# A change to a kernel

A Trainium2 kernel in raw Bass. Each change is traced through the code before it is run; then its result is given, and at the end why.

## The inputs

From the reference program:

~~~python
kernel_name = 'mk_early_fusion_d1_tok_img768_r4_0e612b'
~~~

The reference program's inputs, by name, type and shape:

~~~text
x: float32 [32, 3, 224, 224]
txt: float32 [32, 77, 192]
L0_tok_W: float32 [192, 3, 16, 16]
L0_tok_b: float32 [192]
L0_attn_dw_w: float32 [192, 1, 9]
L0_attn_pw_w: float32 [12, 16, 16]
L0_attn_pw_b: float32 [192]
L0_attn_ak_w: float32 [12, 9, 16]
L0_attn_ak_b: float32 [108]
L0_attn_pt_w: float32 [192, 192]
L0_attn_pt_b: float32 [192]
L0_ffn_Wg: float32 [192, 8]
L0_ffn_W1: float32 [8, 192, 1024]
L0_ffn_W2: float32 [8, 512, 192]
~~~

## The kernel

This version passes the check below. Parts that the changes do not touch are left out, as marked.

~~~python
import numpy as np
import concourse.bass as bass
from concourse import mybir
from contextlib import ExitStack
B, CIN, IMG, PATCH = 32, 3, 224, 16
GRID = IMG // PATCH
CURVE = 16
TI, TT, D = CURVE * CURVE, 77, 192
L = TI + TT
KC = CIN * PATCH * PATCH // 128
H, IPG, K = 12, 16, 9
PAD = (K - 1) // 2
# ... lines 13 to 15 left out
E, TOPK, HID = 8, 2, 512
CAP = int(1.2 * B * L / E)
SLOT_TILE, CHUNK = 640, 128
HALF = SLOT_TILE // 2
TPE = -(-TOPK * CAP // SLOT_TILE)
CAPE = TPE * SLOT_TILE
CAPK = CAPE // TOPK
MIX, MIXP = CAPK // SLOT_TILE, CAPK % SLOT_TILE * CHUNK // SLOT_TILE
NS = E * CAPE
N = B * L
EPS = 1e-5
NPAIR = B // 2
CT = [128, 128, TT]
ROW = 2 * D + H * K
SEG, R = 16, 21
LROWS = SEG * R + 2 * PAD
GIMG = 128 // SEG
NG = B // GIMG
RL = L - (SEG - 1) * R
SLICES = [(0, 8), (8, 16), (16, R)]
NSL = len(SLICES)
WIDE = max(b - a for a, b in SLICES)
LOWN = SLICES[-1][1] - SLICES[-1][0]
BIG = 1e30
NIT = NG + 1
LOB, LOA, META = D, D + D2, 2 * D
XW = META + 8
WSCALE = 64.0
def build(nc, x, txt, wpatch, tokb, dw, pw, pwb, akA, akB, akb, ptA, ptB, ptb, wg, wgpair, W1, W2,
          ident, lower, revrank, valid, slotbase, tokid, out):
    fp32, fp16, i32, u16 = mybir.dt.float32, mybir.dt.float16, mybir.dt.int32, mybir.dt.uint16
    ALU, ACT, AX = mybir.AluOpType, mybir.ActivationFunctionType, mybir.AxisListType
    rows = nc.dram_tensor("token_rows", (B, LROWS, ROW), fp32, kind="Internal").ap()
    xslots = nc.dram_tensor("expert_inputs", (NS, XW), u16, kind="Internal").ap()
    def wait(eng, sem, value):
        if isinstance(value, int) and value <= 0:
            return
        eng.wait_ge(sem, value)
# ... lines 54 to 56 left out
    with top:
# ... lines 58 to 60 left out
                    lambda n: stack.enter_context(nc.semaphore(n)))
# ... lines 62 to 75 stand in the diff
            idn = sb("identity", [128, 128])
# ... lines 77 to 94 left out
            mv = sb("mean_var", [128, 6, 2])
# ... lines 96 to 103 stand in the diff
            akb_sb = sb("akb_sb", [128, H * K])
            kmax = sb("kmax", [128, R * H])
# ... lines 106 to 112 stand in the diff
            tmp21 = sb("tmp21", [128, 2, R])
            xTr = [sb(f"xTr{n}", [128, 3 * 128]) for n in range(2)]
            wgA, wgP, wgC = sb("wgA", [128, E]), sb("wgP", [128, 2 * E]), sb("wgC", [128, E])
            low_sb, ones = sb("lower_sb", [128, 128]), sb("ones", [128, TOPK * E * R])
            rev, val, tid = sb("rev", [128, R * E]), sb("val", [128, R]), sb("token_numbers", [128, R])
# ... lines 118 to 127 left out
            gap, ex, w12 = sb("gap", [128, R]), sb("ex", [128, R]), sb("w12", [128, TOPK, R])
# ... lines 129 to 135 stand in the diff
            first_loaded = sem("first_loaded")
            const_loaded = sem("const_loaded")
            zeroed = sem("zeroed")
            empty_set = sem("empty_set")
            margins_done = sem("margins_done")
            fill_done = sem("fill_done")
# ... lines 142 to 145 left out
            h_ready = sem("h_ready")
# ... lines 147 to 154 stand in the diff
            qT_done = sem("qT_done")
            key_ready = sem("key_ready")
            ca_done = sem("ca_done")
# ... lines 158 to 162 left out
            hg_loaded = sem("hg_loaded")
            step = sem("vector_step")
            sc_ready, sc_exp = sem("sc_ready"), sem("sc_exp")
# ... lines 166 to 172 stand in the diff
            tr_ready, tr_evac, lg_ready, lg_read = sem("tr_ready"), sem("tr_evac"), sem("lg_ready"), sem("lg_read")
            routed = sem("routed")
            gap_ready, ex_ready = sem("gap_ready"), sem("ex_ready")
            cnt_ready, pre_ready, pre_read = sem("cnt_ready"), sem("pre_ready"), sem("pre_read")
            idx_ready, scattered, rows_sent = sem("idx_ready"), sem("scattered"), sem("rows_sent")
            h_stored = [sem(f"h_stored{s}") for s in range(NSL)]
            block = st.enter_context(nc.Block())
            CONSTS = [(idn[:, :], ident), (wp_sb[:, :, :], wpatch), (tokb_sb[:, :], tokb), (dw_sb[:, :, :], dw),
# ... lines 181 to 183 left out
                      (rev[:, :], revrank), (val[:, :], valid), (sbase[:, :], slotbase), (tid[:, :], tokid)]
# ... lines 185 to 202 stand in the diff
            def _(sp):
# ... lines 204 to 265 left out
                def body(it):
                    pairs, groups = not first(it, NIT - 1), not first(it)
                    for q in range(PPI):
# ... lines 269 to 282 left out
                        if pairs:
                            store(j, u)
                            if not (first(it, NG - 1) and q >= 2):
                                load_txt(j + 1, u)
# ... lines 287 to 416 stand in the diff
                   .then_inc(margins_done, 16)
                tiles = xslots.rearrange("(e t p j) f -> e p t (j f)", t=TPE, p=CHUNK, e=E)
# ... lines 419 to 429 stand in the diff
                            parts = [(0, 0, D)] if m == 0 else [(2 * 128, 0, 128), (D, 128, D2)]
                            for to, ch, n in parts:
                                last = nc.scalar.activation(
                                    qn[u][:, c, to:to + n], rowb[u][:, c, m, D + ch:D + ch + n], ACT.Identity,
                                    bias=rs[:, 1, 2 * c + m:2 * c + m + 1], scale=rs[:, 0, 2 * c + m:2 * c + m + 1])
                    last.then_inc(qn_ready, 1)
# ... lines 436 to 441 left out
                def scores_out(p, j, u):
                    for c in range(3):
                        act.wait_ge(kern_ready, 3 * p + c + 1)
                        if c == 0:
                            wait(act, row_stored[u], 64 * j)
                        T = CT[c]
                        nc.scalar.copy(rowb[u][0:T, c, :, 2 * D:2 * D + HA * K],
                                       bankN[0:T, 0:2 * HA * K].rearrange("p (m k) -> p m k", m=2))
                        nc.scalar.copy(rowb[u][0:T, c, :, 2 * D + HA * K:ROW],
                                       bankN[0:T, 2 * HA * K:2 * H * K].rearrange("p (m k) -> p m k", m=2))\
                          .then_inc(kern_evac, 1)
# ... lines 453 to 463 stand in the diff
                                                    bias=rs2[:, 1, r:r + 1], scale=rs2[:, 0, r:r + 1])
                    last.then_inc(xn_ready, 1)
                def routing_out(g, lo, hi):
                    for n in range(lo, hi):
                        act.wait_ge(tr_ready, NQ * g + n + 1)
                        if n == 0:
# ... lines 470 to 536 stand in the diff
                        dve.wait_ge(h_ready, 2 * p + c + 1)
                        V.tensor_tensor(rowb[u][:, c, :, D:2 * D],
                                        bankH[c][:, 0:2 * D].rearrange("p (m d) -> p m d", m=2),
                                        tokb_sb[:, :].rearrange("p (m d) -> p m d", m=2), ALU.add)\
                            .then_inc(h_in_rows, 1)
                    dve.wait_ge(txt_loaded[u], 16 * (j + 1))
                    dve.wait_ge(h_in_rows, 2 * p + 2)
                    for c in (2, 0, 1):
                        for m in range(2):
# ... lines 546 to 552 stand in the diff
                    last.then_inc(aggr_done, 1)
                def attend(p, u, t):
                    dve.wait_ge(key_ready, 3 * p + t + 1)
                    wait(dve, kern_ready, 3 * p - 3)
                    V.scalar_tensor_tensor(ca[u][:, t, :], bankK[(u + t) % 2][:, 0:L],
                                           pwb_sb[:, t // 2:t // 2 + 1], qT[u][:, t, PAD:PAD + L],
                                           ALU.add, ALU.mult).then_inc(ca_done, 1)
                    T = CT[t]
                    dve.wait_ge(v_ready, 3 * p + t + 1)
                    V.tensor_tensor(rowb[u][0:T, t, :, 0:D],
                                    bankV[0:T, 0:2 * D].rearrange("p (m d) -> p m d", m=2),
# ... lines 564 to 578 stand in the diff
                    after(g, a)
                    a = done(V.tensor_reduce(kmax[:, :], kb[:, :, :], AX.X, ALU.max))
                    after(g, a)
                    V.tensor_tensor(kb[:, :, :], kb[:, :, :], kmax[:, :].unsqueeze(2).to_broadcast([128, R * H, K]),
                                    ALU.subtract).then_inc(sc_ready, 1)
                def softmax_end(g):
                    dve.wait_ge(sc_exp, g + 1)
                    a = done(V.tensor_reduce(ksum[:, :], kb[:, :, :], AX.X, ALU.add))
                    after(g, a)
                    a = done(V.reciprocal(krec[:, :], ksum[:, :]))
                    after(g, a)
                    V.tensor_tensor(kb[:, :, :], kb[:, :, :], krec[:, :].unsqueeze(2).to_broadcast([128, R * H, K]),
                                    ALU.mult).then_inc(weights_done, 1)
                    dve.wait_ge(weights_done, g + 1)
                def window(g, s):
# ... lines 594 to 596 left out
                    def mult(k):
                        if k >= 2:
                            after(g, added[k - 2])
                        made[k] = done(V.tensor_tensor(
                            prod[k % 2][:, 0:(hi - lo) * D].rearrange("p (a d) -> p a d", d=IPG),
                            vx[:, (lo + k) * D:(hi + k) * D].rearrange("p (a d) -> p a d", d=IPG),
                            kb[:, lo * H:hi * H, k:k + 1].to_broadcast([128, (hi - lo) * H, IPG]), ALU.mult))
                    def add(k):
                        after(g, max(made[k], added.get(k - 1, 0)))
                        added[k] = done(V.tensor_tensor(acc, acc, prod[k % 2][:, 0:(hi - lo) * D], ALU.add))
                    mult(0)
                    yield
                    for k in range(1, K):
                        mult(k)
                        yield
                        if s == 0 and k == 1:
                            dve.wait_ge(hg_loaded, 16 * GIMG * (g + 1))
                        add(k - 1)
                        yield
                    add(K - 1)
# ... lines 617 to 624 stand in the diff
                        if r == SLICES[s][0]:
# ... lines 626 to 632 left out
                def top_two(g):
# ... lines 634 to 658 left out
                    V.tensor_tensor(gap[:, :], m12[:, 1, :], m12[:, 0, :], ALU.subtract).then_inc(gap_ready, 1)
# ... lines 660 to 662 left out
                    after(g, a)
# ... lines 664 to 672 stand in the diff
                    b = done(V.reciprocal(w12[:, 0, :], gap[:, :]))
# ... lines 674 to 698 left out
                    a = done(V.tensor_tensor(keep[:, :, :], keep[:, :, :],
                                             val[:, :].unsqueeze(1).to_broadcast([128, TOPK, R]), ALU.mult))
# ... lines 701 to 714 stand in the diff
                dve.wait_ge(const_loaded, NCONST)
                for t in range(2):
# ... lines 717 to 726 stand in the diff
                    beside = {
# ... lines 728 to 784 stand in the diff
                def patch(p, j, u):
                    pe.wait_ge(x_loaded[u], 16 * (j + 1))
                    for c in range(2):
                        wait(pe, h_in_rows, 2 * p + c - 1)
                        for m in range(2):
                            for kc in range(KC):
                                mm = T_.matmul(bankH[c][:, m * D:(m + 1) * D],
# ... lines 792 to 794 left out
                def transposes(p, u):
                    pe.wait_ge(qn_ready, p + 1)
                    for t in range(3):
                        wait(pe, qT_done, 3 * p + t - 1)
                        for c in range(3):
                            T = CT[c]
# ... lines 801 to 821 left out
                def scores(p, u, c):
# ... lines 823 to 825 left out
                    for t in range(3):
                        mm = T_.matmul(bankN[0:T, t * n:(t + 1) * n], ca[u][:, t, 128 * c:128 * c + T],
                                       (akB_sb if t == 2 else akA_sb)[:, :], start=True, stop=True)
                    mm.then_inc(kern_ready, 1)
                def logits(g, p):
                    pe.wait_ge(qT_done, 3 * p + 3)
                    pe.wait_ge(kern_evac, 3 * p)
                    for n, r in enumerate(PAIRS):
                        have = sum(r + 1 >= hi for _, hi in SLICES) + 1
                        pe.wait_ge(xn_ready, NSL * g + have)
# ... lines 836 to 842 stand in the diff
                        if n:
                            route(g, n - 1)
                        yield
                    route(g, NQ - 1).then_inc(lg_ready, 1)
# ... lines 847 to 857 left out
                def counts_before(g, p):
                    pe.wait_ge(cnt_ready, g + 1)
                    pe.wait_ge(v_evac, 3 * p)
                    T_.matmul(bankV[:, 0:16], low_sb[:, :], cnt[:, :], start=True, stop=True)
                    T_.matmul(bankV[:, 16:32], ones[:, 0:128], cnt[:, :], start=True, stop=True).then_inc(pre_ready, 1)
                ROUNDS = [(1, 3, 5, 7), (), (0, 1, 2, 3, 4, 5, 6, 7)]
                pe.wait_ge(first_loaded, 16 * NFIRST)
                pe.wait_ge(zeroed, 1)
# ... lines 866 to 889 stand in the diff
                        routing = q == 3 and groups
# ... lines 891 to 893 left out
                        router = logits(it - 1, p) if routing else None
# ... lines 895 to 910 left out
                        if routing:
# ... lines 912 to 923 stand in the diff
            NJ, NCH = HID // 128, SLOT_TILE // CHUNK
# ... lines 925 to 929 left out
            NMETA = 5
# ... lines 931 to 968 left out
            def _(sp):
# ... lines 970 to 976 left out
                def body(i):
                    for t in range(BODY):
# ... lines 979 to 985 left out
                        if t % TPE == 1 and not (is_last(i) and ee == 1):
                            e = 2 * i + ee + 1
                            wait(sp, w_high, e)
                            wait(sp, w_low, e)
                            load_w(e)
                load_w(0)
                loop(sp, body)
# ... lines 993 to 999 stand in the diff
                        pool.wait_ge(y_evac, NG2 * (n + 1))
                        if t % TPE == 0:
                            for v2 in range(2):
                                wait(pool, added[v2], adds(v2, i, t))
                        settled(pool)
                        for c in range(NCH):
                            nc.gpsimd.indirect_dma_start(
                                out=out[:, :], out_offset=bass.IndirectOffsetOnAxis(ap=meta[t % NMETA][:, c, 0:1], axis=0),
                                in_=yb[v][:, c, :], in_offset=None, compute_op=ALU.add).then_inc(added[v], 16)
# ... lines 1009 to 1160 left out
                def body(i):
                    for t in range(BODY):
                        if t + 1 < BODY:
                            tr(i, t + 1)
                        elif not is_last(i):
                            tr(i + 1, 0)
                        up(i, t)
                        if t:
                            down(i, t - 1)
                    down(i, BODY - 1)
# ... lines 1171 to 1239 left out
~~~

## The check

Each version is built for the chip and then run in the instruction-level simulator with its race detector on. The run must end, and the outputs must be finite and agree with the reference within bounds. A version can fail by a data race, a semaphore race, a deadlock, NaN or inf, wrong values, a read of memory that it has not written, or a refusal by the build. The simulator fills memory that was never written with NaN and refuses most reads of bytes that still belong to an earlier tile.

## Change 1, to the kernel above

~~~diff
--- before.py
+++ after.py
@@ -62,14 +62,14 @@
         sb, _, sem = allocator(top)
         passed = sem("passed")
         idn16 = sb("identity16", [128, 128], fp16)
-        xrow = sb("slot_rows", [128, R, XW], u16)
-        xrow16 = xrow[:, :, :].bitcast(fp16)
+        xrow = [sb(f"slot_rows{n}", [128, R, XW], u16) for n in range(2)]
+        xrow16 = [x_[:, :, :].bitcast(fp16) for x_ in xrow]
         idx = sb("slots", [128, TOPK, R], i32)
-        def scatter_rows(n, done):
+        def scatter_rows(g, n, done):
             k, r = n // R, n % R
             nc.gpsimd.indirect_dma_start(
                 out=xslots[:, :], out_offset=bass.IndirectOffsetOnAxis(ap=idx[:, k, r:r + 1], axis=0),
-                in_=xrow[:, r, :], in_offset=None, bounds_check=NS - 1, oob_is_err=False).then_inc(done, 16)
+                in_=xrow[g % 2][:, r, :], in_offset=None, bounds_check=NS - 1, oob_is_err=False).then_inc(done, 16)
         st = ExitStack()
         with st:
             sb, pb, sem = allocator(st)
@@ -96,8 +96,6 @@
             rs = sb("rstd", [128, 2, 6])
             tmp6 = sb("tmp6", [128, 2, 6])
             cst = sb("pool_constants", [128, 3, R])
-            zeros = sb("zeros", [128, ROW])
-            empty = [sb(f"empty_slots{v}", [CHUNK, SLOT_TILE // CHUNK, XW], u16) for v in range(2)]
             vx = sb("window_values", [128, (R + 2 * PAD) * D])
             kb = sb("kb", [128, R * H, K])
             hg = sb("hidden_group", [128, R, D])
@@ -106,7 +104,9 @@
             ksum = sb("ksum", [128, R * H])
             krec = sb("krec", [128, R * H])
             prod = [sb(f"prod{n}", [128, WIDE * D]) for n in range(2)]
-            prodP = [empty[v][:, :, :].rearrange("p j f -> p (j f)").bitcast(fp32)[:, 0:LOWN * D] for v in range(2)]
+            zeros = kb[:, :, :].rearrange("p a k -> p (a k)")[:, 0:ROW]
+            EMPTY = SLOT_TILE // CHUNK * XW // 2
+            empty = [prod[v][:, 0:EMPTY].bitcast(u16).rearrange("p (j f) -> p j f", f=XW) for v in range(2)]
             stats2 = sb("stats2", [128, R, 6])
             mv2 = sb("mean_var2", [128, R, 2])
             rs2 = sb("rstd2", [128, 2, R])
@@ -129,7 +129,7 @@
             bankH = [pb(f"bankH{c}") for c in range(2)]
             bankT = [pb(f"bankT{c}") for c in range(2)]
             bankK = [pb(f"bankK{c}") for c in range(2)]
-            bankL = [bankK[0], bankK[1], bankH[0]]
+            bankL = [[bankK[0], bankK[1], bankH[0]], [bankH[1], bankT[0], bankT[1]]]
             prodL = [xb[u][:, 0, 0:SLICES[0][1] * D] for u in range(2)]
             bankV = pb("bankV")
             bankN = pb("bankN")
@@ -147,8 +147,7 @@
             h_in_rows = sem("h_in_rows")
             stats_done = sem("stats_done")
             aggr_done = sem("aggr_done")
-            pool_step = sem("pool_step")
-            pool_step2 = sem("pool_step2")
+            ln_step, ln2_step = sem("ln_step"), sem("ln2_step")
             cst_set = sem("cst_set")
             qn_ready = sem("qn_ready")
             tq_ready = sem("tq_ready")
@@ -166,7 +165,6 @@
             weights_done = sem("weights_done")
             tap_made, tap_summed = sem("tap_made"), sem("tap_summed")
             sum_out = sem("sum_out")
-            pool_sum = sem("pool_sum")
             window_done = sem("window_done")
             aggr2_done = sem("aggr2_done")
             xn_ready, xh_ready, xl_ready = sem("xn_ready"), sem("xh_ready"), sem("xl_ready")
@@ -185,18 +183,22 @@
             NFIRST = 3
             NCONST = 16 * (len(CONSTS) - NFIRST)
             NFILL = 2 * E
-            NPOOL = 4
             PAIRS = [min(2 * n, R - 2) for n in range(-(-R // 2))]
             NQ = len(PAIRS)
+            NLN = 4
             hgf = hg[:, :, :].rearrange("p r d -> p (r d)")
-            LCOLS = [min(512, SLICES[0][1] * D - b * 512) for b in range(len(bankL))]
+            NPE = len(bankL)
+            LCOLS = [min(512, SLICES[0][1] * D - b * 512) for b in range(len(bankL[0]))]
             AFTER = [sum(r + 2 <= hi for r in PAIRS) for hi in [0] + [hi for _, hi in SLICES]]
             NST = GIMG + 1
             GI3 = 2 * (GIMG // 2 - 1)
+            PUT = SLICES[0][1] * D
             NSC = TOPK * R
             PPI = GIMG // 2
             def first(it, n=0):
                 return isinstance(it, int) and it == n
+            def norms(g, s):
+                return NSL * g + ((0, 2, 1)[s] if g == NG - 1 else s)
             def last_pair(it, q):
                 return first(it, NG - 1) and q == PPI - 1
             @block.sync
@@ -287,130 +289,89 @@
                     if pairs:
                         load_vk(it, GI3, GIMG)
                         load_hidden(it)
-                for it in range(2):
+                for it in range(NIT):
                     body(it)
-                with sp.Fori(2, NIT - 2) as it:
-                    body(it)
-                body(NG - 1)
-                body(NIT - 1)
                 for s in range(NSL):
                     sp.wait_ge(h_stored[s], 16 * NST * NG)
             @block.gpsimd
             def _(pool):
                 for k, c in enumerate((-0.5, EPS, -1.0)):
                     nc.gpsimd.memset(cst[:, k, :], c).then_inc(cst_set, 1)
+                pool.wait_ge(cst_set, 3)
                 pool.wait_ge(zeroed, 1)
                 for v in range(2):
-                    nc.gpsimd.iota(empty[v][:, :, :].bitcast(i32)[:, :, META // 2:META // 2 + 1],
+                    nc.gpsimd.iota(prod[v][:, 0:EMPTY].bitcast(i32).rearrange("p (j f) -> p j f", f=XW // 2)[:, :, META // 2:META // 2 + 1],
                                    [[1, SLOT_TILE // CHUNK]], base=N + v * SLOT_TILE,
                                    channel_multiplier=SLOT_TILE // CHUNK).then_inc(empty_set, 1)
-                pool.wait_ge(cst_set, 3)
-                def layer_norm(mean, var, tmp, res, n, sem_, at):
+                def layer_norm(mean, var, tmp, res, n, done, at):
                     TTn = nc.gpsimd.tensor_tensor
-                    TTn(tmp[:, 0, :], var, cst[:, 1, 0:n], ALU.add).then_inc(sem_, 1)
-                    pool.wait_ge(sem_, at + 1)
-                    TTn(res[:, 0, :], tmp[:, 0, :], cst[:, 0, 0:n], ALU.pow).then_inc(sem_, 1)
-                    pool.wait_ge(sem_, at + 2)
-                    TTn(tmp[:, 1, :], mean, res[:, 0, :], ALU.mult).then_inc(sem_, 1)
-                    pool.wait_ge(sem_, at + 3)
-                    TTn(res[:, 1, :], tmp[:, 1, :], cst[:, 2, 0:n], ALU.mult).then_inc(sem_, 1)
+                    TTn(tmp[:, 0, :], var, cst[:, 1, 0:n], ALU.add).then_inc(done, 1)
+                    pool.wait_ge(done, at + 1)
+                    TTn(res[:, 0, :], tmp[:, 0, :], cst[:, 0, 0:n], ALU.pow).then_inc(done, 1)
+                    pool.wait_ge(done, at + 2)
+                    TTn(tmp[:, 1, :], mean, res[:, 0, :], ALU.mult).then_inc(done, 1)
+                    pool.wait_ge(done, at + 3)
+                    TTn(res[:, 1, :], tmp[:, 1, :], cst[:, 2, 0:n], ALU.mult).then_inc(done, 1)
                 def pair_norm(p):
                     pool.wait_ge(aggr_done, p + 1)
                     wait(pool, qn_ready, p)
-                    layer_norm(mv[:, :, 0], mv[:, :, 1], tmp6, rs, 6, pool_step, NPOOL * p)
-                def group_norm(g, s):
-                    ss, n = slice(*SLICES[s]), SLICES[s][1] - SLICES[s][0]
-                    pool.wait_ge(aggr2_done, NSL * g + s + 1)
-                    layer_norm(mv2[:, ss, 0], mv2[:, ss, 1], tmp21[:, :, ss], rs2[:, :, ss], n, pool_step2,
-                               NPOOL * (NSL * g + s))
+                    layer_norm(mv[:, :, 0], mv[:, :, 1], tmp6, rs, 6, ln_step, NLN * p)
+                def slice_norm(g, s):
+                    ss, n = slice(*SLICES[s]), norms(g, s)
+                    pool.wait_ge(aggr2_done, n + 1)
+                    layer_norm(mv2[:, ss, 0], mv2[:, ss, 1], tmp21[:, :, ss], rs2[:, :, ss], SLICES[s][1] - SLICES[s][0],
+                               ln2_step, NLN * n)
                 def low_parts(g, s):
                     ss = slice(*SLICES[s])
                     pool.wait_ge(xh_ready, NSL * g + s + 1)
-                    nc.gpsimd.tensor_tensor(xrow16[:, ss, LOB:LOA], hg[:, ss, 128:D], xrow16[:, ss, 128:D], ALU.subtract)
-                    nc.gpsimd.tensor_tensor(xrow16[:, ss, LOA:META], hg[:, ss, 0:128], xrow16[:, ss, 0:128], ALU.subtract)\
+                    x16 = xrow16[g % 2]
+                    nc.gpsimd.tensor_tensor(x16[:, ss, LOB:LOA], hg[:, ss, 128:D], x16[:, ss, 128:D], ALU.subtract)
+                    nc.gpsimd.tensor_tensor(x16[:, ss, LOA:META], hg[:, ss, 0:128], x16[:, ss, 0:128], ALU.subtract)\
                         .then_inc(xl_ready, 1)
-                def window(g):
-                    lo, hi = SLICES[-1]
-                    acc = hg[:, lo:hi, :].rearrange("p a d -> p (a d)")
-                    at = 2 * K * g
-                    def mult(k):
-                        if k >= 2:
-                            pool.wait_ge(pool_sum, at + 2 * (k - 1) + 1)
-                        nc.gpsimd.tensor_tensor(
-                            prodP[k % 2].rearrange("p (a d) -> p a d", d=IPG),
-                            vx[:, (lo + k) * D:(hi + k) * D].rearrange("p (a d) -> p a d", d=IPG),
-                            kb[:, lo * H:hi * H, k:k + 1].to_broadcast([128, (hi - lo) * H, IPG]), ALU.mult)\
-                            .then_inc(pool_sum, 1)
-                    def add(k):
-                        pool.wait_ge(pool_sum, at + 2 * k + (2 if k < K - 1 else 1))
-                        nc.gpsimd.tensor_tensor(acc, acc, prodP[k % 2], ALU.add).then_inc(pool_sum, 1)
-                    if first(g):
-                        pool.wait_ge(fill_done, 16 * NFILL)
-                    pool.wait_ge(weights_done, g + 1)
-                    mult(0)
-                    pool.wait_ge(hg_loaded, 16 * GIMG * (g + 1))
-                    yield
-                    for k in range(1, K):
-                        mult(k)
-                        yield
-                        add(k - 1)
-                        yield
-                    add(K - 1)
-                    yield
                 def scatter(g, part):
                     if part == 0:
                         pool.wait_ge(idx_ready, g + 1)
                         pool.wait_ge(xl_ready, NSL * g + NSL)
+                        if g == 0:
+                            pool.wait_ge(fill_done, 16 * NFILL)
                         settled(pool)
-                    for n in range(part * NSC // 3, (part + 1) * NSC // 3):
-                        scatter_rows(n, scattered)
-                    if part == 2:
+                    for n in range(part * NSC // PPI, (part + 1) * NSC // PPI):
+                        scatter_rows(g, n, scattered)
+                    if part == PPI - 1:
                         pool.wait_ge(scattered, 16 * NSC * (g + 1))
                         pool.sem_inc(rows_sent, 1)
-                pool.sem_inc(rows_sent, 1)
+                def body(it):
+                    for q in range(PPI):
+                        if not last_pair(it, q):
+                            pair_norm(PPI * it + q + 1)
+                        if it > 1:
+                            scatter(it - 2, q)
+                        if it and q:
+                            slice_norm(it - 1, q - 1)
+                        if it and q == 3:
+                            for s in range(NSL):
+                                low_parts(it - 1, s)
                 pair_norm(0)
-                def body(it):
-                    older = not first(it) and not first(it, 1)
-                    groups, g = not first(it), it - 1
-                    sums = window(g)
-                    def part(n):
-                        for _ in range(n):
-                            next(sums)
-                    for q in range(PPI):
-                        if q == 3 and groups:
-                            for s in (1, 2):
-                                group_norm(g, s)
-                        if not first(it, NIT - 1) and not last_pair(it, q):
-                            pair_norm(PPI * it + q + 1)
-                        if older and q == 0:
-                            scatter(it - 2, 0)
-                            scatter(it - 2, 1)
-                        if older and q == 1:
-                            scatter(it - 2, 2)
-                        if q == 1 and groups:
-                            part(K if first(it, NIT - 1) else 5)
-                            group_norm(g, 0)
-                        if q == 2 and groups:
-                            part(K if first(it, NIT - 1) else 13)
-                        if q == 3 and groups:
-                            for s in range(NSL):
-                                low_parts(g, s)
-                for it in range(2):
+                for it in range(NG):
                     body(it)
-                with pool.Fori(2, NIT - 2) as it:
-                    body(it)
-                body(NG - 1)
-                body(NIT - 1)
+                for q in range(PPI):
+                    scatter(NG - 2, q)
+                slice_norm(NG - 1, 0)
+                low_parts(NG - 1, 0)
+                for s in (2, 1):
+                    slice_norm(NG - 1, s)
+                for s in (1, 2):
+                    low_parts(NG - 1, s)
                 pool.wait_ge(idx_ready, NG)
             @block.scalar
             def _(act):
                 for dst, src in CONSTS[NFIRST:]:
                     act.dma_start(dst, src).then_inc(const_loaded, 16)
                 act.wait_ge(zeroed, 1)
-                act.dma_start(rows[:, 0:PAD, :], zeros[0:B, :].unsqueeze(1).to_broadcast([B, PAD, ROW]))\
+                act.dma_start(rows[:, 0:PAD, :], zeros[0:B].unsqueeze(1).to_broadcast([B, PAD, ROW]))\
                    .then_inc(margins_done, 16)
                 tail = LROWS - PAD - L
-                act.dma_start(rows[:, PAD + L:LROWS, :], zeros[0:B, :].unsqueeze(1).to_broadcast([B, tail, ROW]))\
+                act.dma_start(rows[:, PAD + L:LROWS, :], zeros[0:B].unsqueeze(1).to_broadcast([B, tail, ROW]))\
                    .then_inc(margins_done, 16)
                 act.dma_start(out[N:N + 2 * SLOT_TILE, :].rearrange("(p j) d -> p j d", p=CHUNK),
                               zeros[0:CHUNK, 0:D].unsqueeze(1).to_broadcast([CHUNK, 2 * SLOT_TILE // CHUNK, D]))\
@@ -419,11 +380,11 @@
                 def fill(q):
                     for e in range(E // PPI * q, E // PPI * (q + 1)):
                         for v in range(2):
-                            act.dma_start(tiles[e][:, v::2, :], empty[v][:, :, :].rearrange("p j f -> p (j f)").unsqueeze(1)
+                            act.dma_start(tiles[e][:, v::2, :], prod[v][:, 0:EMPTY].bitcast(u16).unsqueeze(1)
                                           .to_broadcast([CHUNK, (TPE + 1 - v) // 2, SLOT_TILE // CHUNK * XW]))\
                                .then_inc(fill_done, 16)
                 def normalise(p, u):
-                    act.wait_ge(pool_step, NPOOL * (p + 1))
+                    act.wait_ge(ln_step, NLN * (p + 1))
                     wait(act, tq_ready, 3 * p - 3)
                     for c in (0, 1, 2):
                         for m in range(2):
@@ -453,11 +414,11 @@
                 def high_parts(g, s):
                     act.wait_ge(xn_ready, NSL * g + s + 1)
                     if s == 0:
-                        act.wait_ge(rows_sent, g + 1)
+                        wait(act, rows_sent, g - 1)
                     ss = slice(*SLICES[s])
-                    nc.scalar.copy(xrow16[:, ss, 0:D], hg[:, ss, :]).then_inc(xh_ready, 1)
+                    nc.scalar.copy(xrow16[g % 2][:, ss, 0:D], hg[:, ss, :]).then_inc(xh_ready, 1)
                 def normalise_slice(g, s):
-                    act.wait_ge(pool_step2, NPOOL * (NSL * g + s + 1))
+                    act.wait_ge(ln2_step, NLN * (norms(g, s) + 1))
                     act.wait_ge(h_stored[s], 16 * NST * (g + 1))
                     for r in range(*SLICES[s]):
                         last = nc.scalar.activation(hg[:, r, :], hg[:, r, :], ACT.Identity,
@@ -470,67 +431,81 @@
                             wait(act, lg_ready, g)
                         if n > 1:
                             act.wait_ge(routed, (NQ - 1) * g + n - 1)
-                        nc.scalar.copy(xTr[n % 2][:, :], bankT[n % 2][:, 0:384]).then_inc(tr_evac, 1)
+                        nc.scalar.copy(xTr[n % 2][:, :], (bankK if g == NG - 1 else bankT)[n % 2][:, 0:384]).then_inc(tr_evac, 1)
+                def sum_evacuated(s):
+                    act.wait_ge(tap_summed, K * (s + 1))
+                    for b, n in enumerate(LCOLS):
+                        last = nc.scalar.copy(hgf[:, s * PUT + b * 512:s * PUT + b * 512 + n], bankL[s][b][:, 0:n])
+                    last.then_inc(sum_out, 1)
+                def last_group(g):
+                    act.wait_ge(sc_ready, g + 1)
+                    nc.scalar.activation(kb[:, :, :], kb[:, :, :], ACT.Exp).then_inc(sc_exp, 1)
+                    sum_evacuated(0)
+                    normalise_slice(g, 0)
+                    routing_out(g, 0, 2)
+                    high_parts(g, 0)
+                    routing_out(g, 2, AFTER[1])
+                    sum_evacuated(1)
+                    normalise_slice(g, 1)
+                    routing_out(g, AFTER[1], AFTER[2])
+                    normalise_slice(g, 2)
+                    routing_out(g, AFTER[2], NQ)
+                    for s in (1, 2):
+                        high_parts(g, s)
+                    act.wait_ge(gap_ready, g + 1)
+                    nc.scalar.activation(ex[:, :], gap[:, :], ACT.Exp).then_inc(ex_ready, 1)
                 def body(it):
-                    pairs, groups = not first(it, NIT - 1), not first(it)
+                    if it == NIT - 1:
+                        last_group(it - 1)
+                        return
+                    groups = it > 0
                     for q in range(PPI):
                         p, j, u = PPI * it + q, 2 * it + q // 2, q % 2
-                        more = pairs and not last_pair(it, q)
+                        more = not last_pair(it, q)
                         if q == 3 and groups:
-                            for s in (1, 2):
-                                normalise_slice(it - 1, s)
-                                if not pairs:
-                                    routing_out(it - 1, AFTER[s], AFTER[s + 1])
-                            if pairs:
-                                routing_out(it - 1, AFTER[1], NQ)
+                            normalise_slice(it - 1, 2)
+                        if more:
+                            normalise(p + 1, 1 - u)
+                        if q == 3 and groups:
+                            routing_out(it - 1, AFTER[1], NQ)
                             for s in (1, 2):
                                 high_parts(it - 1, s)
-                        if more:
-                            normalise(p + 1, 1 - u)
-                        if first(it):
+                        if it == 0:
                             if q == 0:
                                 act.wait_ge(empty_set, 2)
                             fill(q)
                         if q == 0 and groups:
                             act.wait_ge(sc_ready, it)
                             nc.scalar.activation(kb[:, :, :], kb[:, :, :], ACT.Exp).then_inc(sc_exp, 1)
-                            if not pairs:
-                                act.wait_ge(tap_summed, K)
-                                for b, n in enumerate(LCOLS):
-                                    last = nc.scalar.copy(hgf[:, b * 512:b * 512 + n], bankL[b][:, 0:n])
-                                last.then_inc(sum_out, 1)
                         if more:
                             tiles_out(p + 1, 1 - u)
                         if q == 3 and groups:
                             act.wait_ge(gap_ready, it)
                             nc.scalar.activation(ex[:, :], gap[:, :], ACT.Exp).then_inc(ex_ready, 1)
-                        if pairs:
-                            scores_out(p, j, u)
+                        scores_out(p, j, u)
                         if groups and q == 1:
                             normalise_slice(it - 1, 0)
                             high_parts(it - 1, 0)
                         if groups and q == 2:
+                            normalise_slice(it - 1, 1)
                             routing_out(it - 1, 0, AFTER[1])
                 normalise(0, 0)
                 tiles_out(0, 0)
-                for it in range(2):
+                for it in range(NIT):
                     body(it)
-                with act.Fori(2, NIT - 2) as it:
-                    body(it)
-                body(NG - 1)
-                body(NIT - 1)
             @block.vector
             def _(dve):
                 V = nc.vector
                 for u in range(2):
                     V.memset(qT[u][:, :, :], 0.0)
                     V.memset(rowb[u][:, 2, :, D:2 * D], 0.0)
-                V.memset(xrow[:, :, META:XW], 0)
-                V.memset(empty[0][:, :, :], 0)
-                V.memset(empty[1][:, :, :], 0)
+                for n in range(2):
+                    V.memset(xrow[n][:, :, META:XW], 0)
+                V.memset(empty[0], 0)
+                V.memset(empty[1], 0)
                 V.memset(ones[:, :], 1.0)
                 V.memset(base[:, :], 0.0)
-                V.memset(zeros[:, :], 0.0).then_inc(zeroed, 1)
+                V.memset(zeros, 0.0).then_inc(zeroed, 1)
                 def norm(p, j, u):
                     wait(dve, row_stored[u], 64 * j)
                     for c in range(2):
@@ -546,7 +521,7 @@
                             last = V.bn_stats(stats[:, 2 * c + m, :], rowb[u][:, c, m, D:2 * D])
                     last.then_inc(stats_done, 1)
                     dve.wait_ge(stats_done, p + 1)
-                    wait(dve, pool_step, NPOOL * p)
+                    wait(dve, ln_step, NLN * p)
                     settled(dve)
                     for n in range(6):
                         last = V.bn_aggr(mv[:, n, :], stats[:, n, :])
@@ -564,15 +539,13 @@
                                     ptb_sb[0:T, :].rearrange("p (m d) -> p m d", m=2), ALU.add)\
                         .then_inc(v_evac, 1)
                 counted = [0]
-                per_group = []
                 def done(ins):
                     ins.then_inc(step, 1)
                     counted[0] += 1
                     return counted[0]
                 def after(g, k):
-                    dve.wait_ge(step, g * per_group[0] + k if per_group else k)
+                    dve.wait_ge(step, k)
                 def softmax_top(g):
-                    counted[0] = 0
                     dve.wait_ge(vk_loaded, 16 * 3 * GIMG * (g + 1))
                     kbf = kb[:, :, :].rearrange("p (r h) k -> p r (h k)", h=H)
                     a = done(V.tensor_tensor(kbf, kbf, akb_sb[:, :].unsqueeze(1).to_broadcast([128, R, H * K]), ALU.add))
@@ -617,8 +590,6 @@
                     after(g, added[K - 1])
                     yield
                 def slice_stats(g, s):
-                    if s == NSL - 1:
-                        dve.wait_ge(pool_sum, 2 * K * (g + 1))
                     settled(dve)
                     for r in range(*SLICES[s]):
                         ins = V.bn_stats(stats2[:, r, :], hg[:, r, :])
@@ -664,9 +635,7 @@
                     V.tensor_reduce(cnt[:, :], ohv[:, :, :], AX.X, ALU.add).then_inc(cnt_ready, 1)
                     a = done(V.tensor_tensor_scan(inc[:, :], ones[:, :], ohv[:, :, :].rearrange("p a r -> p (a r)"), 0.0,
                                                   ALU.mult, ALU.add))
-                PLACES_STEPS = 16
                 def places(g):
-                    before = counted[0]
                     dve.wait_ge(ex_ready, g + 1)
                     b = done(V.tensor_scalar(gap[:, :], ex[:, :], 1.0, None, ALU.add))
                     after(g, b)
@@ -701,14 +670,13 @@
                     after(g, a)
                     a = done(V.scalar_tensor_tensor(slotk[:, :, :], slotk[:, :, :], -float(NS), keep[:, :, :],
                                                     ALU.add, ALU.mult))
-                    dve.wait_ge(rows_sent, g + 1)
-                    V.tensor_copy(xrow[:, :, :].bitcast(fp32)[:, :, META // 2 + 1:META // 2 + 3],
+                    wait(dve, rows_sent, g)
+                    V.tensor_copy(xrow[g % 2][:, :, :].bitcast(fp32)[:, :, META // 2 + 1:META // 2 + 3],
                                   w12[:, :, :].rearrange("p k r -> p r k"))
-                    V.tensor_copy(xrow[:, :, :].bitcast(i32)[:, :, META // 2:META // 2 + 1], tid[:, :].unsqueeze(2))
+                    V.tensor_copy(xrow[g % 2][:, :, :].bitcast(i32)[:, :, META // 2:META // 2 + 1], tid[:, :].unsqueeze(2))
                     after(g, a)
                     V.tensor_scalar(idx[:, :, :], slotk[:, :, :], float(NS), None, ALU.add).then_inc(idx_ready, 1)
                     done(V.tensor_scalar(tid[:, :], tid[:, :], float(GIMG * L), None, ALU.add))
-                    assert counted[0] == before + PLACES_STEPS
                 dve.wait_ge(first_loaded, 16 * NFIRST)
                 V.tensor_copy(idn16[:, :], idn[:, :])
                 norm(0, 0, 0)
@@ -717,10 +685,36 @@
                     for k in range(K):
                         last = V.tensor_scalar(conv_w[:, t, k, :], pw_sb[:, t, :], dw_sb[:, t, k:k + 1], None, ALU.mult)
                 last.then_inc(conv_w_ready, 1)
+                def last_group(g):
+                    own = window(g, NSL - 1)
+                    softmax_top(g)
+                    softmax_end(g)
+                    n = SLICES[0][1]
+                    for s in range(NPE):
+                        lo = SLICES[s][0]
+                        for k in range(K):
+                            at = K * s + k
+                            if at >= 2:
+                                dve.wait_ge(tap_summed, at - 1)
+                            V.tensor_tensor(prodL[at % 2].rearrange("p (a d) -> p a d", d=IPG),
+                                            vx[:, (lo + k) * D:(lo + k + n) * D].rearrange("p (a d) -> p a d", d=IPG),
+                                            kb[:, lo * H:(lo + n) * H, k:k + 1].to_broadcast([128, n * H, IPG]), ALU.mult)\
+                                .then_inc(tap_made, 1)
+                            if at == 1:
+                                dve.wait_ge(hg_loaded, 16 * GIMG * (g + 1))
+                            next(own)
+                            if at == K + 2:
+                                dve.wait_ge(sum_out, 1)
+                                slice_stats(g, 0)
+                    slice_stats(g, 2)
+                    dve.wait_ge(sum_out, 2)
+                    slice_stats(g, 1)
+                    top_two(g)
+                    places(g)
                 def body(it):
-                    pairs, groups = not first(it, NIT - 1), not first(it)
+                    groups = it > 0
                     g = it - 1
-                    sums = [window(g, s) for s in range(NSL - 1)]
+                    sums = [window(g, s) for s in range(NSL)]
                     def part(s, n):
                         for _ in range(n):
                             next(sums[s])
@@ -728,57 +722,37 @@
                         (0, 1): lambda: softmax_top(g),
                         (0, 2): lambda: softmax_end(g),
                         (0, 3): lambda: part(0, 7),
-                        (1, 1): lambda: part(0, 6),
-                        (1, 2): lambda: (part(0, 5), slice_stats(g, 0)),
-                        (1, 3): lambda: part(1, 4),
+                        (1, 0): lambda: part(0, 3),
+                        (1, 1): lambda: part(0, 4),
+                        (1, 2): lambda: (part(0, 4), slice_stats(g, 0)),
+                        (1, 3): lambda: part(1, 7),
+                        (2, 0): lambda: part(1, 3),
                         (2, 1): lambda: part(1, 4),
-                        (2, 2): lambda: part(1, 4),
-                        (2, 3): lambda: part(1, 4),
-                        (3, 0): lambda: (part(1, 2), slice_stats(g, 1), slice_stats(g, 2)),
+                        (2, 2): lambda: (part(1, 4), slice_stats(g, 1)),
+                        (2, 3): lambda: part(2, 12),
+                        (3, 0): lambda: (part(2, 6), slice_stats(g, 2)),
                         (3, 3): lambda: top_two(g),
                     } if groups else {}
-                    if groups and not first(it, 1):
+                    if it == 1:
+                        dve.wait_ge(fill_done, 16 * NFILL)
+                    if it > 1:
                         places(g - 1)
-                    if not pairs:
-                        softmax_top(g)
-                        softmax_end(g)
-                        for k in range(K):
-                            if k >= 2:
-                                dve.wait_ge(tap_summed, k - 1)
-                            n = SLICES[0][1]
-                            V.tensor_tensor(prodL[k % 2].rearrange("p (a d) -> p a d", d=IPG),
-                                            vx[:, k * D:(k + n) * D].rearrange("p (a d) -> p a d", d=IPG),
-                                            kb[:, 0:n * H, k:k + 1].to_broadcast([128, n * H, IPG]), ALU.mult)\
-                                .then_inc(tap_made, 1)
-                            if k == 1:
-                                dve.wait_ge(hg_loaded, 16 * GIMG * (g + 1))
-                            part(1, 1)
-                        part(1, 1)
-                        dve.wait_ge(sum_out, 1)
-                        slice_stats(g, 0)
-                        part(1, 2 * K - 10)
-                        slice_stats(g, 1)
-                        slice_stats(g, 2)
-                        top_two(g)
-                        places(g)
+                    if it == NIT - 1:
+                        last_group(g)
                         return
                     for q in range(PPI):
                         p, j, u = PPI * it + q, 2 * it + q // 2, q % 2
                         for t in range(4):
-                            if (q, t) in beside:
+                            if t and (q, t) in beside:
                                 beside[q, t]()
-                            if t < 3 and pairs:
+                            if t < 3:
                                 attend(p, u, t)
-                            if t == 0 and pairs and not last_pair(it, q):
+                            if t == 0 and not last_pair(it, q):
                                 norm(p + 1, j + u, 1 - u)
-                    if groups and not per_group:
-                        per_group.append(counted[0] + PLACES_STEPS)
-                for it in range(2):
+                            if t == 0 and (q, t) in beside:
+                                beside[q, t]()
+                for it in range(NIT):
                     body(it)
-                with dve.Fori(2, NIT - 2) as it:
-                    body(it)
-                body(NG - 1)
-                body(NIT - 1)
             @block.tensor
             def _(pe):
                 T_ = nc.tensor
@@ -836,7 +810,7 @@
                         if n > 1:
                             pe.wait_ge(tr_evac, NQ * g + n - 1)
                         for i in range(3):
-                            mm = T_.transpose(bankT[n % 2][:, i * 128:(i + 1) * 128],
+                            mm = T_.transpose((bankK if g == NG - 1 else bankT)[n % 2][:, i * 128:(i + 1) * 128],
                                               hg[:, r:r + 2, :].rearrange("p r d -> p (r d)")[:, i * 128:(i + 1) * 128],
                                               idn[:, :])
                         mm.then_inc(tr_ready, 1)
@@ -866,24 +840,31 @@
                 patch(0, 0, 0)
                 transposes(0, 0)
                 patch(1, 0, 1)
+                def last_group(g):
+                    router = logits(g, NPAIR - 1)
+                    counts_before(g - 1, NPAIR)
+                    pe.wait_ge(hg_loaded, 16 * B)
+                    pe.wait_ge(ca_done, 3 * NPAIR)
+                    pe.wait_ge(h_in_rows, 2 * NPAIR)
+                    for s in range(NPE):
+                        for b, n in enumerate(LCOLS):
+                            T_.matmul(bankL[s][b][:, 0:n], idn[:, :], hgf[:, s * PUT + b * 512:s * PUT + b * 512 + n],
+                                      start=True, stop=False)
+                        for k in range(K):
+                            pe.wait_ge(tap_made, K * s + k + 1)
+                            for b, n in enumerate(LCOLS):
+                                mm = T_.matmul(bankL[s][b][:, 0:n], idn[:, :], prodL[(K * s + k) % 2][:, b * 512:b * 512 + n],
+                                               start=False, stop=(k == K - 1))
+                            mm.then_inc(tap_summed, 1)
+                            if s == 1 and k in (4, 5, 6, 7):
+                                next(router)
+                    for _ in router:
+                        pass
+                    counts_before(g, NPAIR)
                 def body(it):
                     pairs, groups = not first(it, NIT - 1), not first(it)
                     if not pairs:
-                        counts_before(it - 2, NPAIR)
-                        pe.wait_ge(hg_loaded, 16 * B)
-                        pe.wait_ge(ca_done, 3 * NPAIR)
-                        pe.wait_ge(h_in_rows, 2 * NPAIR)
-                        for b, n in enumerate(LCOLS):
-                            T_.matmul(bankL[b][:, 0:n], idn[:, :], hgf[:, b * 512:b * 512 + n], start=True, stop=False)
-                        for k in range(K):
-                            pe.wait_ge(tap_made, k + 1)
-                            for b, n in enumerate(LCOLS):
-                                mm = T_.matmul(bankL[b][:, 0:n], idn[:, :], prodL[k % 2][:, b * 512:b * 512 + n],
-                                               start=False, stop=(k == K - 1))
-                            mm.then_inc(tap_summed, 1)
-                        for _ in logits(it - 1, NPAIR - 1):
-                            pass
-                        counts_before(it - 1, NPAIR)
+                        last_group(it - 1)
                         return
                     for q in range(PPI):
                         p, j, u = PPI * it + q, 2 * it + q // 2, q % 2
@@ -912,12 +893,8 @@
                             pe.wait_ge(lg_read, it)
                         for c in range(3):
                             scores(p, u, c)
-                for it in range(2):
+                for it in range(NIT):
                     body(it)
-                with pe.Fori(2, NIT - 2) as it:
-                    body(it)
-                body(NG - 1)
-                body(NIT - 1)
         st = ExitStack()
         with st:
             sb, pb, sem = allocator(st)
@@ -993,7 +970,7 @@
             @block.gpsimd
             def _(pool):
                 for n in range(TOPK * R):
-                    scatter_rows(n, last_sent[n // R])
+                    scatter_rows(NG - 1, n, last_sent[n // R])
                 def body(i):
                     for t in range(BODY):
                         n, v = BODY * i + t, t % 2
~~~

### Trace

1. The diff, hunk by hunk.
- `xrow` becomes two buffers, indexed `g % 2`.
- `zeros` becomes a view of `kb`; `empty` becomes views of `prod`; `prodP` goes.
- `bankL` gains a second set, `[bankH[1], bankT[0], bankT[1]]`.
- `pool_step`, `pool_step2`, `pool_sum` go; `ln_step`, `ln2_step` come. `norms(g, s)` numbers the last group's slices 0, 2, 1.
- All `Fori` loops become Python loops over `range(NIT)`.
- Pool loses its window; scatter is spread over four parts; `rows_sent` loses its initial increment.
- Scalar, Vector and Tensor get `last_group`. `after` uses absolute `step` counts.
- In the last group the routing transposes use `bankK`.

2. Shapes. NG = 32/8 = 4, NIT = 5, NQ = 11, AFTER = [0, 4, 8, 11]. XW = 392 and EMPTY = 5·392/2 = 980 fp32, against 8·192 = 1536 in `prod`. The i32 view splits 980 into 5·196, with column 192 inside. ROW = 492 fits in `kb`'s 2268. Those views are legal.

3. Space. `xrow` adds 21·392·2 = 16464 bytes; `zeros` frees 1968 and the empties 7840, so the first stage grows by 6656. The second stage keeps the second `xrow` too. Neither total can be formed from the printed lines.

4. Can the window overwrite `prod` while the fill DMAs still read it? `if it == 1: dve.wait_ge(fill_done, 16 * NFILL)` stands before the first window, and NFILL = 16 matches 4 parts × 2 experts × 2 views. It closes. Pool's iota into `prod` follows `zeroed`, and the fills follow `empty_set` = 2.

5. `zeros` in `kb` is read by three margin DMAs raising `margins_done` to 48. The first `kb` load is on the sync queue in omitted lines, so its wait cannot be checked; the loads fetch rows whose margins these DMAs write.

6. `xrow` reuse. `high_parts(g, 0)` waits for `rows_sent` ≥ g-1, so group g-2, the last user of that buffer, has been scattered. `places(g)` waits for `rows_sent` ≥ g because `idx` is single. Pool sends group it-2 in body `it`, with `places(it-2)` at that body's start on Vector. For g = 3, `rows_sent` 3 comes from Pool's tail `scatter(NG - 2, q)`, which precedes its last norms. No cycle, and no write ahead of a scatter.

7. Window yields are 1 + 16 + 1 = 18. Parts give 7+3+4+4, 7+3+4+4 and 12+6, each 18. The last group calls `next(own)` 2·9 = 18 times. The first add into `hg` falls at the third call, after `hg_loaded` at `at == 1`.

8. Does `last_group` deadlock? Tensor stops at tap 13 for `xn_ready`. That needs slice 0's sum out (tap_summed 9), then Vector's `slice_stats(g, 0)` at tap 11, which needed tap_summed 10. Both precede tap 13. Four router steps (n = 0..3) need slice 0 only. Scalar's `routing_out` of 2 and 3 waits for `routed` 1 and 2, supplied by the second and third steps. `sum_evacuated(1)` then waits for tap_summed 18, reached after tap 17. It runs through, provided the hidden stores arrive.

9. Banks. Set 1 is written after `h_in_rows` 32 (`bankH[1]`) and after the previous router's `tr_evac`, through its final route. `bankK` is rewritten by transposes only behind slice 0's `xn_ready`, which follows its evacuation. The Trainium skill's page on PSUM says engine accesses to one bank and quadrant must be kept apart; these chains do so.

10. Pool and Scalar in the last group. Vector runs stats in the order 0, 2, 1, so slice 2 takes n = 10 and slice 1 takes n = 11. `slice_norm` waits for `aggr2_done` 11 and 12; `normalise_slice` waits for `ln2_step` 44 for slice 2 and 48 for slice 1. `norms` keeps those two counters right.

11. Which other counters depend on slice order? `normalise_slice` also waits for `h_stored[s]`: the hidden slice must be stored before it is normalised in place. The store must follow the slice's finished sum, and `window_done` is a single semaphore. In `slice_stats` there is a branch at the slice's first statistic, `if r == SLICES[s][0]:`, whose body is omitted. The sync block's store lines are omitted too, and the diff changes nothing in them but the loop around `body`.

12. Before the change every group, the last included, ran stats 0, 1, 2, so the unchanged store side fits a counter rising in that order. Take a store of slice 1 released at NSL·3 + 2 = 11. Now the eleventh count comes from `slice_stats(g, 2)`, issued before `dve.wait_ge(sum_out, 2)`. At that moment slice 1's sum may still be in `bankL[1]`, and Scalar's copy `hgf[:, s * PUT + ...]` is still to write rows 8..16 of `hg`. The DMA would read those rows while the copy writes them, with no wait between. The later wait on `h_stored[1]` orders only the normalisation, not the copy.

13. Could something printed save it? `norms` appears in `slice_norm` and `normalise_slice` only; no store line uses it. Slices 1 and 2 might both be released at 12, which would be safe, but no printed line shows that. `xn_ready` and `xh_ready` keep the order 0, 1, 2 because Scalar normalises in that order, so they are sound.

14. Weighing. Aliases, buffer turns, generator counts, banks and the tap hand-off hold on the printed lines. The open place is the reordered last group: one order-counted semaphore feeding an unchanged store queue, while only two counters were renumbered. The exact store wait is unseen, so this is not certain. The forecast is an unordered DMA read of `hg` slice 1 against Scalar's evacuation of its sum; the unseen space total is a lesser risk.

Verdict before the run: it fails with a data race (chance of passing: 42 in 100).

### Result

The version failed with a data race.

~~~text
RaceCondition: Single-core race (core 0)
WRITE(hidden_group) without proper synchronization with prior op READ(hidden_group) that updates h_stored1 to 448, but this WRITE only waited on h_stored1 >= 432. The prior op is SDMA packets on HWDGE queue of SP (qSPDynamicHW) engines 0,1,2,3,4,5,6,7 (#317 on engine 0).
Prior Instruction I-473 :  SP DMACopy wait:S[window_done]>=11 out=[dt.float32@out_0_set+1596480:[[63936, 8], [1, 1536]]] in=[dt.float32@hidden_group_set+62016:[[64512, 8], [1, 1536]]] queue=qSPDynamicHW mode=Copy oob_is_err=True cce_op=AluOpType.bypass single_packet=False ant_dge_precooked=False  update:S[h_stored1]+=16
Current Instruction I-1894 : ACT TensorCopy wait:S[tap_summed]>=18 out=[dt.float32@hidden_group_set+1536:[[4032, 128], [1, 512]]] in=[dt.float32@bankH1_set:[[512, 128], [1, 512]]] 
~~~

## Trying a fix

Step 12 found it: the DMA at `window_done` >= 11 raises `h_stored1` from 432 to 448, reading slice 1, while I-1894 still copies `bankH1` there. The repair must put `sum_out` 2 before count eleven; moving Vector's wait up does so and keeps the order 0, 2, 1.

~~~diff
--- before.py
+++ after.py
@@ -707,6 +707,6 @@
                                 dve.wait_ge(sum_out, 1)
                                 slice_stats(g, 0)
+                    dve.wait_ge(sum_out, 2)
                     slice_stats(g, 2)
-                    dve.wait_ge(sum_out, 2)
                     slice_stats(g, 1)
                     top_two(g)
~~~

With the wait first, count 11 follows Scalar's last copy of slice 1, so its store reads finished rows; slice 2, likely released at 12, was summed by Vector earlier. Counts and buffers stay as they were. No cycle arises: `sum_evacuated(1)` needs tap 18 and slice 0's routing, neither of which waits for Vector's later statistics. The remaining risk is a fault in the tail or second stage that the stopped run hid. Chance of passing: 80 in 100.

The patched version passed the check.

The patch puts `sum_out` 2 ahead of `slice_stats(g, 2)`, and the pass fits count 11 being raised there, in a left-out line; the patched version was not run on a chip. It cures the fault with the order 0, 2, 1 kept, and gives up the overlap of slice 2's statistics with Scalar's evacuation of slice 1. The forecast's release of slice 2 at 12 guesses at a left-out line, and is marked there only as likely. The repair did not have to put `sum_out` 2 before count eleven: a store of slice 1 that waits for count 12 in the last group would also come after Scalar's copy, but the store's lines are left out.

## Why change 1 failed

The rule comes from the message and the Trainium skill's overview: engines synchronize only through semaphores. A store released by a count is safe when the step that supplies that count, or another wait of the store, comes after the last write of the sum to the rows that it reads, and the next write of those rows waits for the store; a new order of the slices can break the first of these.

Before the change, Vector itself summed slice 1 and ran `slice_stats(g, 1)` after that sum and before `slice_stats(g, 2)`. A chip could be harmed, since the store can save rows without their window sum.

The trace in hindsight. Step 12 decided it, and the message confirms the pair and the number. Step 1 holds a false statement, though the verdict does not rest on it: it says that all `Fori` loops become loops over `range(NIT)`, but Pool's becomes `for it in range(NG)` with a written-out tail, which step 6 uses correctly. Steps 11 and 12 rested on left-out lines, the store's wait and the increment inside `slice_stats`. The message's `window_done` of 11 settles the first and rules out step 13's alternative of release at 12. The patched version bears out the second: it moves one wait ahead of `slice_stats(g, 2)` and passes. The lesser risk in step 14, space, did not occur, since the version was built and ran. The open load order of step 5 raised no complaint in the patched version, which keeps those lines.

To carry over. When a change reorders the producers of one counting semaphore, list every waiter that reads a count as a particular slice, unchanged DMA queues included, and check which slice now supplies each count and what is complete by then.
